# A change to a kernel

A Trainium2 kernel in raw Bass. Each change is traced through the code before it is run; then its result is given, and at the end why.

## The inputs

From the reference program:

~~~python
kernel_name = 'mk_metaformer_d4_conv_nchw256_r2_1d916c'
~~~

The reference program's inputs, by name, type and shape:

~~~text
x: float32 [8, 128, 32, 32]
L0_conv_w_off: float32 [27, 128, 3, 3]
L0_conv_b_off: float32 [27]
L0_conv_w_conv: float32 [128, 1152]
L0_ffn_gate_w: float32 [128, 8]
L0_ffn_gate_b: float32 [8]
L0_ffn_W1: float32 [8, 128, 256]
L0_ffn_b1: float32 [8, 256]
L0_ffn_W2: float32 [8, 256, 128]
L0_ffn_b2: float32 [8, 128]
L1_conv_weight: float32 [128, 128, 3, 3]
L1_conv_bias: float32 [128]
L1_ffn_W_gat: float32 [128, 16]
L1_ffn_att_src: float32 [4, 4]
L1_ffn_att_dst: float32 [4, 4]
L1_ffn_b_gat: float32 [16]
L1_ffn_ln_gamma: float32 [16]
L1_ffn_ln_beta: float32 [16]
L1_ffn_W1: float32 [4, 128, 256]
L1_ffn_b1: float32 [4, 256]
L1_ffn_W2: float32 [4, 256, 128]
L1_ffn_b2: float32 [4, 128]
L1_ffn_edge_index: int32 [2, 524288]
L2_conv_W_in: float32 [128, 512]
L2_conv_conv_w: float32 [256, 1, 4]
L2_conv_conv_b: float32 [256]
L2_conv_W_x: float32 [256, 40]
L2_conv_W_dt: float32 [8, 256]
L2_conv_b_dt: float32 [256]
L2_conv_A_log: float32 [256, 16]
L2_conv_D: float32 [256]
L2_conv_W_out: float32 [256, 128]
L2_ffn_router_w: float32 [8, 128]
L2_ffn_w1: float32 [8, 128, 128]
L2_ffn_b1: float32 [8, 128]
L2_ffn_w2: float32 [8, 128, 128]
L2_ffn_b2: float32 [8, 128]
L3_conv_W: float32 [128, 128, 3, 3]
L3_ffn_gate_w: float32 [128, 8]
L3_ffn_gate_b: float32 [8]
L3_ffn_w1: float32 [8, 128, 512]
L3_ffn_b1: float32 [8, 512]
L3_ffn_w2: float32 [8, 512, 128]
L3_ffn_b2: float32 [8, 128]
~~~

## The kernel

This version passes the check below. Parts that the changes do not touch are left out, as marked.

~~~python
from contextlib import ExitStack
import numpy as np
import concourse.bass as bass
from concourse import mybir
FP32 = mybir.dt.float32
I32 = mybir.dt.int32
U32 = mybir.dt.uint32
BF16 = mybir.dt.bfloat16
ALU = mybir.AluOpType
ACT = mybir.ActivationFunctionType
AX = mybir.AxisListType
P = 128
IMAGES, SIDE = 8, 32
POS = SIDE * SIDE
# ... lines 15 to 17 left out
TILES = TOKENS // P
# ... lines 19 to 30 left out
class Core:
# ... lines 32 to 48 left out
    def image(self, b):
# ... lines 50 to 74 left out
def layernorm(K, tag, eps, padded):
# ... lines 76 to 80 left out
    def view(i, h):
        if padded:
            return K.image(i)[:, 1 + 16 * h:17 + 16 * h, 1:1 + SIDE]
# ... lines 84 to 141 left out
def conv_taps(pe, K, i, h, out, weights):
    for t in range(TAPS):
        ky, kx = t // 3, t % 3
        rhs = K.image(i)[:, 16 * h + ky:16 * h + ky + 16, kx:kx + SIDE]
# ... lines 146 to 208 left out
def deformable(K, tag):
# ... lines 210 to 220 left out
    with ExitStack() as ctx:
        sb = lambda n, shape: ctx.enter_context(nc.sbuf_tensor(f"{tag}_{n}", shape, FP32))
# ... lines 223 to 232 left out
        with nc.Block() as block:
# ... lines 234 to 240 left out
            def _(pe):
                pe.wait_ge(loaded, 96)
                pe.sem_inc(used, 2)
                with pe.Fori(0, IMAGES) as i:
# ... lines 245 to 247 left out
                    for h in range(2):
                        for t in range(TAPS):
                            rhs = K.image(i)[:, 16 * h + t // 3:16 * h + t // 3 + 16, t % 3:t % 3 + SIDE]
# ... lines 251 to 279 left out
            def _(act):
                act.wait_ge(loaded, 96)
                act.sem_inc(abs_done, 2)
                with act.Fori(0, IMAGES) as i:
                    for k in range(ZN):
                        c, j = k // ZS, k % ZS
                        act.wait_ge(z_made, i * ZN + k + 1)
                        act.copy(z[:, c, j * ZW:(j + 1) * ZW], z_bank[k % 4][:, 0:ZW]).then_inc(z_copied, 1)
# ... lines 288 to 297 left out
            def _(dve):
# ... lines 299 to 304 left out
                with dve.Fori(0, IMAGES) as i:
                    link = Link(dve, chain, i * 2 * STEPS)
                    dve.tensor_copy(img[:, :].rearrange("p (y x) -> p y x", x=SIDE), K.image(i)[:, 1:1 + SIDE, 1:1 + SIDE]).then_inc(img_ready, 1)
# ... lines 308 to 331 left out
def moe(K, tag, E, F, kind, names):
# ... lines 333 to 338 left out
    with ExitStack() as ctx:
        sb = lambda n, shape, dt=FP32: ctx.enter_context(nc.sbuf_tensor(f"{tag}_{n}", shape, dt))
        gT = sb("gT", [E, TOKENS])
        L = sb("L", [P, TILES, E])
        with ExitStack() as inner:
# ... lines 344 to 347 left out
            hotT = sc("hotT", [E, TOKENS]) if kind == "first" else None
            zero = sc("zero", [E, 1]) if kind == "first" else None
# ... lines 350 to 352 left out
            turns = [(L, gT)] + ([(hot1, hotT)] if kind == "first" else [])
            with nc.Block() as block:
# ... lines 355 to 379 left out
                def _(act):
# ... lines 381 to 383 left out
                    for _, dst in turns:
                        for g in range(BLOCKS):
                            act.wait_ge(turned, n + 1)
                            act.copy(dst[:, g * BLK:(g + 1) * BLK], K.bank[1 + n % 2][0:E, :]).then_inc(copied, 1)
                            n += 1
                @block.vector
                def _(dve):
# ... lines 391 to 407 left out
                    else:
# ... lines 409 to 422 left out
                        if kind == "first":
# ... lines 424 to 437 left out
                    if kind == "first":
# ... lines 439 to 453 left out
        with nc.Block() as block:
# ... lines 455 to 463 left out
                with pe.Fori(0, IMAGES) as i:
                    for h in range(2):
                        n = i * 2 + h
                        cols = bass.ds(i * POS + h * BLK, BLK)
                        pe.wait_ge(added, n + 1)
                        for k in range(STEPS + LAG):
                            if k < STEPS:
                                e = k // C
                                if k % C == 0 and e >= 3:
                                    pe.wait_ge(hid_gated, n * STEPS + (e - 2) * C)
                                pe.matmul(h_bank[k % 3][:, :], w1[:, e, (k % C) * P:(k % C + 1) * P], K.pad[:, cols], start=True, stop=True).then_inc(hid_ready, 1)
                                if k % C == 0:
                                    pe.matmul(gate_bank[e % 3][:, :], K.ident[0:E, e:e + 1].broadcast_to([E, P]), gT[:, cols], start=True, stop=True).then_inc(gate_spread, 1)
                            if k >= LAG:
                                j = k - LAG
                                pe.wait_ge(hid_gated, n * STEPS + j + 1)
                                pe.matmul(y_bank[h][:, :], w2[:, j, :], hg[j % 3][:, :], start=(j == 0), stop=False)
                        pe.matmul(y_bank[h][:, :], b2[:, :], gT[:, cols], start=False, stop=True).then_inc(y_ready, 1)
            @block.scalar
            def _(act):
                act.wait_ge(wload, 64)
                with act.Fori(0, IMAGES) as i:
                    for h in range(2):
                        n = i * 2 + h
                        for k in range(STEPS):
                            act.wait_ge(hid_ready, n * STEPS + k + 1)
                            act.activation(hid[k % 3][:, :], h_bank[k % 3][:, :], ACT.Relu if kind == "first" else ACT.Gelu, bias=b1[:, k:k + 1]).then_inc(act_done, 1)
            @block.vector
            def _(dve):
                dve.sem_inc(added, 2)
                with dve.Fori(0, IMAGES) as i:
                    for h in range(2):
                        n = i * 2 + h
                        for k in range(STEPS):
                            e = k // C
                            dve.wait_ge(gate_spread, n * E + e + 1)
                            dve.wait_ge(act_done, n * STEPS + k + 1)
                            dve.tensor_tensor(hg[k % 3][:, :], hid[k % 3][:, :], gate_bank[e % 3][:, :], ALU.mult).then_inc(hid_gated, 1)
                        dve.wait_ge(y_ready, n + 1)
                        blk = K.x[:, bass.ds(i * POS + h * BLK, BLK)]
                        if kind == "first":
                            link = Link(dve, ychain, n * 7, apart=True)
                            y = y_bank[h][:, :]
                            clean, tested, other = [f[:, :] for f in fix]
                            dve.wait_ge(added, n + 2)
                            link(dve.tensor_copy(other, y))
                            link(dve.tensor_tensor(tested, other, other, ALU.is_equal))
                            link(dve.tensor_scalar(other, y, -1e4, 1e4, ALU.max, ALU.min))
                            link(dve.memset(clean, 0.0))
                            link(dve.copy_predicated(clean, tested.bitcast(U32), other))
                            link(dve.tensor_scalar(tested, y, 0.0, 0.0, ALU.mult, ALU.is_equal))
                            link(dve.copy_predicated(clean, tested.bitcast(U32), y))
                            dve.tensor_tensor(blk, blk, clean, ALU.add).then_inc(added, 1)
                            continue
                        if kind == "norm2":
                            link = Link(dve, ychain, n)
                            link(dve.tensor_tensor(blk, blk, K.pad[:, bass.ds(i * POS + h * BLK, BLK)], ALU.add))
                        dve.tensor_tensor(blk, blk, y_bank[h][:, :], ALU.add).then_inc(added, 1)
D_INNER, D_STATE, D_CONV, DT_RANK = 256, 16, 4, 8
HALVES = D_INNER // P
DIRECTIONS = 4
DT_ROWS = 96
def flipped(t, d):
    g = t.rearrange("p (y x) -> p y x", x=SIDE)
    if d == 0:
        return g
    if d == 1:
        return g[:, :, ::-1]
    return g[:, ::-1, :] if d == 2 else g[:, ::-1, ::-1]
def state_space(K, tag):
    nc, a = K.nc, K.a
    sem = lambda name: K.sem(f"{tag}_{name}")
    EXP_AND_LN = "natural_log_exp_and_others"
    STEPS, STATES_AHEAD, RING = HALVES * D_STATE, 2, 4
    loaded, const_ready, chain_v, chain_a = sem("loaded"), sem("const_ready"), sem("chain_vector"), sem("chain_act")
    made, freed = sem("shared_bank_made"), sem("shared_bank_freed")
    xm_ready, first_tap, conv_done, xs_ready = sem("xm_ready"), sem("first_tap"), sem("conv_done"), sem("xs_ready")
    low_ready, coarse_ready, rest_ready, finer_ready, split_done = sem("low_ready"), sem("coarse_ready"), sem("rest_ready"), sem("finer_ready"), sem("split_done")
    log_ready, dt_ready, prepared, sg_ready = sem("log_ready"), sem("dt_ready"), sem("prepared"), sem("sg_ready")
    b_ready, c_spread, decay_ready = sem("b_ready"), sem("c_spread"), sem("decay_ready")
# ... lines 544 to 550 stand in the diff
    for d in range(DIRECTIONS):
        for k in range(STEPS):
            if k % HALVES == 0 and not (d == DIRECTIONS - 1 and k == STEPS - HALVES):
                use[d, k] = len(use)
            for name, at in list(PREP.items()) + (list(PREP_IMAGE.items()) if d == DIRECTIONS - 1 else []):
                if at == k:
                    use[d, name] = len(use)
    use[DIRECTIONS - 1, "out"] = len(use)
    use[DIRECTIONS - 1, STEPS - HALVES] = len(use)
    PER_IMAGE = len(use)
    with ExitStack() as ctx:
        sb = lambda n, shape, dt=FP32: ctx.enter_context(nc.sbuf_tensor(f"{tag}_{n}", shape, dt))
        w_in, w_x, w_dt, w_out = sb("w_in", [P, 2 * D_INNER]), sb("w_x", [P, HALVES, DT_ROWS + DT_RANK]), sb("w_dt", [DT_ROWS + DT_RANK, D_INNER]), sb("w_out", [P, HALVES, P])
        conv_w, conv_b, b_dt, dd = sb("conv_w", [P, HALVES, D_CONV]), sb("conv_b", [P, HALVES]), sb("b_dt", [P, HALVES]), sb("d", [P, HALVES])
        decay_rate = sb("decay_rate", [P, HALVES, D_STATE])
        pick = sb("pick", [3 * 32, 32], BF16)
        xm, xp = sb("xm", [P, HALVES, POS]), sb("xp", [P, D_CONV - 1 + POS])
        xs, dt, dtx = [[sb(f"{n}{j}", [P, HALVES, POS]) for j in range(2)] for n in ("xs", "dt", "dtx")]
        rest, coarse = sb("rest", [DT_ROWS + DT_RANK, POS]), sb("coarse", [3 * 32, POS], BF16)
        parts = [sb(f"parts{j}", [3 * 32, POS], BF16) for j in range(2)]
        decay, b_all = [[sb(f"{n}{j}", [P, POS]) for j in range(2)] for n in ("decay", "b_all")]
        st = [sb(f"state{j}", [P, POS]) for j in range(RING)]
        out = [sb(f"weighted{j}", [P, POS]) for j in range(2)]
        y, sg = sb("y", [P, HALVES, POS]), sb("sg", [P, HALVES, POS])
        bank, c_bank, y_bank = K.pair[0], K.pair[1], K.pair[2:4]
        def both(pe, to, rows, pieces):
            for half in range(2):
                cols = slice(half * BLK, (half + 1) * BLK)
                for n, (w, rhs) in enumerate(pieces):
                    last = pe.matmul(to[rows, cols], w, rhs(half), start=(n == 0), stop=(n == len(pieces) - 1))
            return last
        with nc.Block() as block:
            @block.sync
            def _(sp):
                for to, src in ((w_in[:, :], "L2_conv_W_in"), (w_x[:, :, :], "L2_conv_W_x"), (w_dt[DT_ROWS:DT_ROWS + DT_RANK, :], "L2_conv_W_dt"), (w_out[:, :, :], "L2_conv_W_out"),
                                (conv_w[:, :, :], "L2_conv_conv_w"), (conv_b[:, :], "L2_conv_conv_b"), (b_dt[:, :], "L2_conv_b_dt"), (dd[:, :], "L2_conv_D"), (decay_rate[:, :, :], "L2_conv_A_log")):
                    sp.dma_start(to, a[src]).then_inc(loaded, 16)
            @block.gpsimd
            def _(pool):
                pool.memset(xp[:, 0:D_CONV - 1], 0.0).then_inc(const_ready, 1)
                pool.sem_inc(fed, RING)
                def dt_x(q, j, h):
                    pool.wait_ge(dt_ready, q * HALVES + h + 1)
                    pool.nop(nofuse=True)
                    pool.tensor_tensor(dtx[j][:, h, :], dt[j][:, h, :], xs[j][:, h, :], ALU.mult).then_inc(prepared, 1)
                dt_x(0, 0, 0)
                dt_x(0, 0, 1)
                with pool.Fori(0, IMAGES) as i:
                    for d in range(DIRECTIONS):
                        g, j = i * DIRECTIONS + d, d % 2
                        pool.wait_ge(prepared, (g + 1) * HALVES)
                        for k in range(STEPS):
                            s, h = k // HALVES, k % HALVES
                            pool.wait_ge(b_ready, g * D_STATE + s + 1)
# ... lines 605 to 612 stand in the diff
                pe.wait_ge(const_ready, 5)
                pe.sem_inc(summed, 2)
                def project(which, image, n):
                    pe.wait_ge(freed, n)
                    both(pe, bank, slice(0, P), [(w_in[:, which * P:(which + 1) * P], lambda half: K.pad[:, bass.ds(image * POS + half * BLK, BLK)])]).then_inc(made, 1)
                def rows_of(q, j, n):
                    pe.wait_ge(xs_ready, (q + 1) * HALVES)
                    pe.wait_ge(freed, n)
                    both(pe, bank, slice(0, DT_ROWS + DT_RANK), [(w_x[:, h, :], lambda half, h=h: xs[j][:, h, half * BLK:(half + 1) * BLK]) for h in range(HALVES)]).then_inc(made, 1)
                def dt_of(q, h, n):
                    pe.wait_ge(low_ready, q + 1)
                    pe.wait_ge(freed, n)
                    rows = slice(DT_ROWS, DT_ROWS + DT_RANK)
                    both(pe, bank, slice(0, P), [(w_dt[rows, h * P:(h + 1) * P], lambda half: rest[rows, half * BLK:(half + 1) * BLK])]).then_inc(made, 1)
                def spread(to, j, row):
                    return both(pe, to, slice(0, P), [(pick[:, row:row + 1].broadcast_to([3 * 32, P]), lambda half: parts[j][:, half * BLK:(half + 1) * BLK])])
                def spread_b(q, j, s, n):
                    pe.wait_ge(split_done, q + 1)
                    pe.wait_ge(freed, n)
                    spread(bank, j, s).then_inc(made, 1)
                project(0, 0, ahead["xm0"])
                project(1, 0, ahead["xm1"])
                rows_of(0, 0, ahead["dbl"])
                dt_of(0, 0, ahead["dt0"])
                dt_of(0, 1, ahead["dt1"])
                spread_b(0, 0, 0, ahead["b0"])
                spread_b(0, 0, 1, ahead["b1"])
                with pe.Fori(0, IMAGES) as i:
                    for d in range(DIRECTIONS):
                        g, j, base = i * DIRECTIONS + d, d % 2, i * PER_IMAGE + AHEAD
                        for k in range(STEPS + 1):
                            pe.wait_ge(weighted, g * STEPS + k + RING)
                            if k < STEPS and k % HALVES == 0:
                                spread(c_bank, j, D_STATE + k // HALVES).then_inc(c_spread, 1)
                            if k >= 1:
                                s, h = (k - 1) // HALVES, (k - 1) % HALVES
                                if s == 0:
                                    pe.wait_ge(y_out, g * HALVES + h + 1)
                                for half in range(2):
                                    cols = slice(half * BLK, (half + 1) * BLK)
                                    last = pe.matmul(y_bank[h][:, cols], K.ident[:, :], out[(k - 1) % 2][:, cols], start=(s == 0), stop=(s == D_STATE - 1))
                                last.then_inc(summed, 1)
                            if (d, k) in use and not (d == DIRECTIONS - 1 and k == STEPS - HALVES):
                                s = k // HALVES + STATES_AHEAD
# ... lines 657 to 663 stand in the diff
                            if k == PREP["dt0"]:
                                dt_of(g + 1, 0, base + use[d, "dt0"])
                            if k == PREP["dt1"]:
                                dt_of(g + 1, 1, base + use[d, "dt1"])
                    pe.wait_ge(y_gated, i + 2)
                    last_d = DIRECTIONS - 1
                    pe.wait_ge(freed, base + use[last_d, "out"])
                    both(pe, bank, slice(0, P), [(w_out[:, h, :], lambda half, h=h: y[:, h, half * BLK:(half + 1) * BLK]) for h in range(HALVES)]).then_inc(made, 1)
                    spread_b(i * DIRECTIONS + DIRECTIONS, 0, 1, base + use[last_d, STEPS - HALVES])
            @block.scalar
            def _(act):
                act.wait_ge(loaded, 16 * 9)
                act.activation(decay_rate[:, :, :], decay_rate[:, :, :], ACT.Exp).then_inc(chain_a, 1)
                act.wait_ge(chain_a, 1)
                act.mul(decay_rate[:, :, :], decay_rate[:, :, :], -1.0).then_inc(chain_a, 1)
                act.wait_ge(chain_a, 2)
                act.wait_ge(const_ready, 5)
                PER_SEQ = 2 + 3 * HALVES
                at = lambda q, n: q * PER_SEQ + 2 + n
                def link(ins, n):
                    ins.then_inc(chain_a, 1)
                    act.wait_ge(chain_a, n)
                def take_xm(h, image, n):
                    act.wait_ge(made, n + 1)
# ... lines 688 to 697 stand in the diff
                    for h in range(HALVES):
                        act.wait_ge(conv_done, q * HALVES + h + 1)
                        act.activation(xs[j][:, h, :], xs[j][:, h, :], ACT.Silu, bias=conv_b[:, h:h + 1]).then_inc(xs_ready, 1)
                    act.preload_act_table_set(EXP_AND_LN)
                def take_rows(q, j, n, first=False):
                    act.wait_ge(made, n + 1)
                    if not first:
                        act.wait_ge(split_done, q)
# ... lines 706 to 714 stand in the diff
                def take_dt(q, j, h, n):
                    act.wait_ge(made, n + 1)
# ... lines 717 to 722 stand in the diff
                def take_b(q, s, n):
                    act.wait_ge(made, n + 1)
                    act.wait_ge(fed, q * STEPS + s * HALVES + 2)
                    act.copy(b_all[s % 2][:, :], bank[:, :]).then_inc(b_ready, 1)
                    act.wait_ge(b_ready, q * D_STATE + s + 1)
# ... lines 728 to 740 stand in the diff
                        g, j, base = i * DIRECTIONS + d, d % 2, i * PER_IMAGE + AHEAD
                        act.wait_ge(dt_ready, (g + 1) * HALVES)
                        for k in range(STEPS):
                            s, h = k // HALVES, k % HALVES
                            act.wait_ge(scanned, g * STEPS + k + 1)
                            act.activation(decay[k % 2][:, :], dt[j][:, h, :], ACT.Exp, scale=decay_rate[:, h, s:s + 1]).then_inc(decay_ready, 1)
                            if h == 0:
                                if k >= HALVES:
                                    n = base + use[d, k - HALVES]
                                else:
                                    n = base + use[d - 1, STEPS - HALVES] if d else base - 1
                                q = (s + 1) // D_STATE
                                take_b(g + q, (s + 1) % D_STATE, n)
                            if d == DIRECTIONS - 1 and k - 2 in (PREP_IMAGE["gate0"], PREP_IMAGE["gate1"]):
                                hh = (k - 2 - PREP_IMAGE["gate0"]) // 2
                                act.wait_ge(made, base + use[d, f"gate{hh}"] + 1)
                                act.wait_ge(y_gated, i + 1)
                                act.activation(sg[:, hh, :], bank[:, :], ACT.Silu).then_inc(sg_ready, 1)
                                act.preload_act_table_set(EXP_AND_LN)
                                act.wait_ge(sg_ready, i * HALVES + hh + 1)
                                act.sem_inc(freed, 1)
# ... lines 762 to 770 stand in the diff
                            if k == PREP["dbl"] + 4:
                                split_rest(g + 1, 1 - j)
# ... lines 773 to 778 stand in the diff
                for m in range(3):
                    dve.tensor_copy(pick[32 * m:32 * m + 32, :], K.ident[32 * m:32 * m + 32, 32 * m:32 * m + 32]).then_inc(const_ready, 1)
                dve.memset(K.pad[:, TOKENS:TOKENS + POS], 0.0).then_inc(const_ready, 1)
                dve.sem_inc(scanned, 2)
                dve.sem_inc(weighted, RING)
                dve.sem_inc(y_out, 2)
                dve.sem_inc(y_gated, 1)
                dve.wait_ge(loaded, 16 * 9)
                dve.wait_ge(const_ready, 5)
                def conv(q, j, h):
                    m = q * HALVES + h
                    dve.wait_ge(first_tap, m + 1)
                    link = Link(dve, chain_v, m * (TAPS_LEFT - 1))
                    for t in range(1, D_CONV):
                        ins = dve.scalar_tensor_tensor(xs[j][:, h, :], xp[:, t:t + POS], conv_w[:, h, t:t + 1], xs[j][:, h, :], ALU.mult, ALU.add)
                        if t < D_CONV - 1:
                            link(ins)
                    ins.then_inc(conv_done, 1)
                def leave_rest(q):
                    dve.wait_ge(coarse_ready, q + 1)
                    dve.tensor_tensor(rest[0:96, :], rest[0:96, :], coarse[:, :], ALU.subtract).then_inc(rest_ready, 1)
                def last_part(q, j):
                    dve.wait_ge(finer_ready, q + 1)
                    dve.tensor_tensor(parts[j][64:96, :], rest[64:96, :], coarse[64:96, :], ALU.subtract).then_inc(split_done, 1)
                def dt_half(q, j, h):
                    dve.wait_ge(log_ready, q * HALVES + h + 1)
                    dve.tensor_tensor(dt[j][:, h, :], dt[j][:, h, :], dtx[j][:, h, :], ALU.add).then_inc(dt_ready, 1)
                def take_y(i, d, h):
                    g, j = i * DIRECTIONS + d, d % 2
                    dve.wait_ge(summed, g * STEPS + STEPS - HALVES + h + 1 + 2)
                    to = flipped(y[:, h, :], d)
                    grid = lambda t: t.rearrange("p (y x) -> p y x", x=SIDE)
                    if d == 0:
                        dve.scalar_tensor_tensor(to, grid(xs[j][:, h, :]), dd[:, h:h + 1], grid(y_bank[h][:, :]), ALU.mult, ALU.add).then_inc(y_out, 1)
                    else:
                        dve.scalar_tensor_tensor(xs[j][:, h, :], xs[j][:, h, :], dd[:, h:h + 1], y_bank[h][:, :], ALU.mult, ALU.add).then_inc(added, 1)
                        dve.wait_ge(added, i * (HALVES * (DIRECTIONS - 1)) + (d - 1) * HALVES + h + 1)
                        dve.tensor_tensor(to, to, grid(xs[j][:, h, :]), ALU.add).then_inc(y_out, 1)
                conv(0, 0, 0)
                conv(0, 0, 1)
                leave_rest(0)
                last_part(0, 0)
                dt_half(0, 0, 0)
                dt_half(0, 0, 1)
                with dve.Fori(0, IMAGES) as i:
                    for d in range(DIRECTIONS):
                        g, j = i * DIRECTIONS + d, d % 2
                        for k in range(STEPS + 1):
                            if k < STEPS:
                                dve.wait_ge(decay_ready, g * STEPS + k + 1)
                                dve.wait_ge(fed, g * STEPS + k + 1 + RING)
                                dve.tensor_tensor_scan(st[k % RING][:, :], decay[k % 2][:, :], st[k % RING][:, :], 0.0, ALU.mult, ALU.add).then_inc(scanned, 1)
                            if d > 0 and k in (1, 2):
                                take_y(i, d - 1, k - 1)
                            if k >= 1:
                                s = (k - 1) // HALVES
                                dve.wait_ge(c_spread, g * D_STATE + s + 1)
# ... lines 836 to 849 stand in the diff
                    dve.wait_ge(y_out, (i + 1) * DIRECTIONS * HALVES + 2)
                    dve.tensor_tensor(y[:, :, :], y[:, :, :], sg[:, :, :], ALU.mult).then_inc(y_gated, 1)
                    dve.wait_ge(made, i * PER_IMAGE + AHEAD + use[DIRECTIONS - 1, "out"] + 1)
                    blk = K.x[:, bass.ds(i * POS, POS)]
                    dve.scalar_tensor_tensor(blk, bank[:, :], 1.0 / DIRECTIONS, blk, ALU.mult, ALU.add).then_inc(freed, 1)
EDGES = 524288
LANE = 128
CHUNK = P * LANE
EC = EDGES // CHUNK
RUNS = EDGES // LANE
COLS = EDGES // P
HEADS, EXPERTS1 = 4, 4
ROW = HEADS * (1 + EXPERTS1)
STATE = HEADS * (2 + EXPERTS1)
NODE_BITS, EDGE_BITS, LANE_BITS = 13, 19, 7
KEY_BASE = 0x20000000
SCAT_SKIP = 1 << 22
def sort_plan():
    plan = []
    for k in range(1, EDGE_BITS + 1):
        if k == LANE_BITS:
            plan.append(("sign", "N", 0, 0, k))
        if k > LANE_BITS:
            plan.append(("turn", "T", 0, 0, k))
            plan += [("stage", "T", j - LANE_BITS, k - LANE_BITS if k < EDGE_BITS else None, k) for j in range(k - 1, LANE_BITS - 1, -1)]
            plan.append(("turn", "N", 0, 0, k))
        for j in range(min(k, LANE_BITS) - 1, -1, -1):
            bit = k if k < LANE_BITS else None if k < 2 * LANE_BITS or k == EDGE_BITS else k - LANE_BITS
            plan.append(("stage", "N", j, bit, k))
    return plan
def compare(dve, src, dst, bit, direction):
    low = 1 << bit
    if direction is None:
        a, b = [t.rearrange("p (m h l) -> p m h l", h=2, l=low) for t in (src, dst)]
        dve.tensor_tensor(b[:, :, 0, :], a[:, :, 0, :], a[:, :, 1, :], ALU.min)
        return dve.tensor_tensor(b[:, :, 1, :], a[:, :, 0, :], a[:, :, 1, :], ALU.max)
    mid = 1 << (direction - 1 - bit)
    a, b = [t.rearrange("p (o d m h l) -> p o d m h l", d=2, m=mid, h=2, l=low) for t in (src, dst)]
    for d in range(2):
        x, z = a[:, :, d, :, 0, :], a[:, :, d, :, 1, :]
        dve.tensor_tensor(b[:, :, d, :, 0, :], x, z, ALU.max if d else ALU.min)
        last = dve.tensor_tensor(b[:, :, d, :, 1, :], x, z, ALU.min if d else ALU.max)
    return last
def sort_edges(K, tag, keys, tables):
    nc, a = K.nc, K.a
    sem = lambda name: K.sem(f"{tag}_{name}")
    loaded, steps, turned, moved = sem("edges_loaded"), sem("steps"), sem("turned"), sem("moved")
    zeros_made, cleared = sem("zeros_made"), sem("tables_cleared")
    plan = sort_plan()
    with ExitStack() as ctx:
        raw = [ctx.enter_context(nc.sbuf_tensor(f"{tag}_raw{j}", [P, COLS], I32)) for j in range(2)]
        sign = ctx.enter_context(nc.sbuf_tensor(f"{tag}_sign", [P, LANE_BITS], FP32))
        ZERO_ROWS = 64
        zeros = ctx.enter_context(nc.sbuf_tensor(f"{tag}_zeros", [P, ZERO_ROWS * max(t.shape[1] for t in tables)], FP32))
        PREP = 9
        with nc.Block() as block:
            @block.sync
            def _(sp):
                for j in range(2):
                    sp.dma_start(raw[j][:, :], a["L1_ffn_edge_index"][j].rearrange("(p f) -> p f", p=P)).then_inc(loaded, 16)
                sp.dma_start(sign[:, :], a["sort_sign"]).then_inc(loaded, 16)
                sp.wait_ge(zeros_made, 1)
                for table in tables:
                    n, width = EDGES // P // ZERO_ROWS, ZERO_ROWS * table.shape[1]
                    sp.dma_start(table.rearrange("(p n e) f -> p n (e f)", p=P, n=n), zeros[:, 0:width].unsqueeze(1).broadcast_to([P, n, width])).then_inc(cleared, 16)
                sp.wait_ge(cleared, 16 * len(tables))
            @block.gpsimd
            def _(pool):
                pool.memset(zeros[:, :], 0.0).then_inc(zeros_made, 1)
            @block.tensor
            def _(pe):
                n, cur, turns = PREP, 0, 0
                for what, layout, bit, direction, k in plan:
                    if what == "turn":
                        pe.wait_ge(steps, n)
                        if turns:
                            pe.wait_ge(moved, 2 * turns)
                        for q in range(4):
                            for c in range(8):
                                at = (8 * q + c) * P
# ... lines 930 to 934 left out
            def move(eng, scalar, layout, k, q, dst):
                out, src = dst[:, q * 8 * P:(q + 1) * 8 * P], K.pair[q][:, :]
                if layout == "T" and LANE_BITS <= k - 1 < 2 * LANE_BITS:
                    low = 1 << (k - 1 - LANE_BITS)
                    o, s = [t.rearrange("p (m d l) -> p m d l", d=2, l=low) for t in (out, src)]
                    if scalar:
                        eng.copy(o[:, :, 0, :], s[:, :, 0, :])
# ... lines 942 to 947 left out
                return eng.copy(out, src) if scalar else eng.tensor_copy(out, src)
# ... lines 949 to 991 left out
def graph_attention(K, tag):
# ... lines 993 to 998 left out
    with ExitStack() as ctx:
        sb = lambda n, shape, dt=FP32: ctx.enter_context(nc.sbuf_tensor(f"{tag}_{n}", shape, dt))
        count, first, end = sb("count", [P, TILES]), sb("first", [P, TILES]), sb("end", [P, TILES])
# ... lines 1002 to 1004 left out
        with ExitStack() as outer:
            src_idx = outer.enter_context(nc.sbuf_tensor(f"{tag}_src_idx", [P, EC + 2, LANE], I32))
            dstf = outer.enter_context(nc.sbuf_tensor(f"{tag}_dstf", [P, EC + 2, LANE], FP32))
            with ExitStack() as inner:
                keys = [inner.enter_context(nc.sbuf_tensor(f"{tag}_keys{j}", [P, COLS], FP32)) for j in range(2)]
                at = sort_edges(K, tag + "s", keys, (dst_at_start, edge_rows))
                count_edges(K, tag + "c", keys[at], keys[1 - at], src_idx, dstf, count, first, end, chunks)
            node_tables(K, tag + "t", h, asrc, adst, node_rows, dst_rows)
            place_starts(K, tag + "p", count, first, adst, dst_at_start)
            edge_pass(K, tag + "e", src_idx, dstf, node_rows, dst_rows, dst_at_start, edge_rows, runs, chunks)
        join_runs(K, tag + "j", runs, run_rows)
        node_scores(K, tag + "n", count, first, end, h, asrc, adst, edge_rows, run_rows)
# ... lines 1017 to 1020 left out
def count_edges(K, tag, keys, lo, src_idx, dstf, count, first, end, chunks):
# ... lines 1022 to 1028 left out
    with ExitStack() as ctx:
        sb = lambda n, shape, dt=FP32: ctx.enter_context(nc.sbuf_tensor(f"{tag}_{n}", shape, dt))
# ... lines 1031 to 1036 left out
        with nc.Block() as block:
# ... lines 1038 to 1060 left out
            def _(dve):
# ... lines 1062 to 1106 left out
                link(dve.tensor_tensor_scan(first[:, :], total[:, :], zero[:, :], 0.0, ALU.add, ALU.add))
                link(dve.tensor_tensor(first[:, :], first[:, :], total[:, :], ALU.subtract))
                link(dve.tensor_tensor(first[:, :], first[:, :], K.bank[2][:, 0:TILES], ALU.add))
                link(dve.tensor_tensor(end[:, :], first[:, :], count[:, :], ALU.add))
def node_tables(K, tag, h, asrc, adst, node_rows, dst_rows):
# ... lines 1112 to 1115 left out
    with ExitStack() as ctx:
        sb = lambda n, shape, dt=FP32: ctx.enter_context(nc.sbuf_tensor(f"{tag}_{n}", shape, dt))
# ... lines 1118 to 1146 left out
def place_starts(K, tag, count, first, adst, dst_at_start):
# ... lines 1148 to 1150 left out
    with ExitStack() as ctx:
        t = ctx.enter_context(nc.sbuf_tensor(f"{tag}_t", [P, TILES], FP32))
        idx = ctx.enter_context(nc.sbuf_tensor(f"{tag}_idx", [P, TILES], I32))
        with nc.Block() as block:
            @block.vector
            def _(dve):
                link = Link(dve, chain)
                link(dve.tensor_scalar(t[:, :], count[:, :], 0.0, float(SCAT_SKIP), ALU.is_equal, ALU.mult))
                link(dve.tensor_tensor(idx[:, :], t[:, :], first[:, :], ALU.add))
# ... lines 1160 to 1166 left out
def edge_pass(K, tag, src_idx, dstf, node_rows, dst_rows, dst_at_start, edge_rows, runs, chunks):
# ... lines 1168 to 1172 left out
    with ExitStack() as ctx:
        sb = lambda n, shape, dt=FP32: ctx.enter_context(nc.sbuf_tensor(f"{tag}_{n}", shape, dt))
# ... lines 1175 to 1291 left out
def join_runs(K, tag, runs, run_rows):
# ... lines 1293 to 1296 left out
    with ExitStack() as ctx:
# ... lines 1298 to 1301 left out
        with nc.Block() as block:
# ... lines 1303 to 1322 left out
            def _(act):
                n = 0
                for s in range(4):
                    for q in range(GROUPS):
                        act.wait_ge(turned, n + 1)
                        act.copy(t[s][:, q * 8 * P:(q + 1) * 8 * P], K.pair[n % 4][0:ROW, :]).then_inc(taken, 1)
# ... lines 1329 to 1360 left out
def node_scores(K, tag, count, first, end, h, asrc, adst, edge_rows, run_rows):
# ... lines 1362 to 1366 left out
    with ExitStack() as ctx:
        sb = lambda n, shape, dt=FP32: ctx.enter_context(nc.sbuf_tensor(f"{tag}_{n}", shape, dt))
# ... lines 1369 to 1375 left out
        with nc.Block() as block:
# ... lines 1377 to 1394 left out
            def _(dve):
# ... lines 1396 to 1401 left out
                link(dve.scalar_tensor_tensor(has_c[:, :], run_f[:, :], float(LANE), first[:, :], ALU.mult, ALU.is_gt))
# ... lines 1403 to 1445 left out
def metaformer(nc, a, stages=None):
    with ExitStack() as ctx:
        K = Core(nc, a, ctx)
        start(K)
        run = {
# ... lines 1451 to 1461 left out
            "l3f": lambda: (layernorm(K, "l3t", 1e-5, False),
                            moe(K, "l3f", 8, 512, "first", ("L3_ffn_w1", "L3_ffn_b1", "L3_ffn_w2", "L3_ffn_b2", "L3_ffn_gate_w", "L3_ffn_gate_b"))),
# ... lines 1464 to 1468 left out
def layouts(v):
# ... lines 1470 to 1491 left out
    for n in ("L2_conv_conv_b", "L2_conv_b_dt", "L2_conv_D"):
        out[n] = inner(v[n])[:, :, 0].copy()
    out["L1_ffn_att"] = np.broadcast_to(np.stack([v["L1_ffn_att_src"].reshape(-1), v["L1_ffn_att_dst"].reshape(-1)]), (P, 2, 16)).copy()
    out["L1_ffn_gat"] = np.broadcast_to(np.stack([v["L1_ffn_b_gat"], v["L1_ffn_ln_gamma"], v["L1_ffn_ln_beta"]]), (P, 3, 16)).copy()
    out["sort_sign"] = (1.0 - 2.0 * ((np.arange(P)[:, None] >> np.arange(LANE_BITS)) & 1)).astype(f32)
    out["column_number"] = np.broadcast_to(np.arange(P, dtype=f32), (P, P)).copy()
# ... lines 1498 to 1502 left out
    for n in ("L0_ffn_gate_b", "L3_ffn_gate_b"):
        out[n] = np.broadcast_to(v[n], (P, v[n].size)).copy()
    out["identity"] = np.eye(P, dtype=f32)
    for e in (4, 8):
        out[f"index{e}"] = np.broadcast_to(np.arange(e, dtype=f32) - 64, (P, TILES, e)).copy()
# ... lines 1508 to 1518 left out
~~~

## The check

Each version is built for the chip and then run in the instruction-level simulator with its race detector on. The run must end, and the outputs must be finite and agree with the reference within bounds. A version can fail by a data race, a semaphore race, a deadlock, NaN or inf, wrong values, a read of memory that it has not written, or a refusal by the build. The simulator fills memory that was never written with NaN and refuses most reads of bytes that still belong to an earlier tile. The race detector takes semaphore waits and drains, with what follows from them, as order. Queue order serves between TensorE's matmuls and transposes, except in the row-tile case below; on another engine it does not order a compute instruction's write after an earlier compute instruction's read, whatever the distance. It also counts as data races, when nothing orders them, two engines on one PSUM bank and 32-partition quadrant, reads included; two matmuls from different row tiles of one tiling mode into one bank and quadrant; and two Pool instructions in which different Q7 cores both read or both write the same 16 partitions, the cores being counted from each operand's start partition. A wait on an engine's compute instruction covers its earlier compute instructions. Most reads of SBUF or PSUM bytes last written under another tensor's name are refused, padding included.

## Change 1, to the kernel above

~~~diff
--- before.py
+++ after.py
@@ -544,7 +544,7 @@
     fed, scanned, weighted, summed = sem("fed"), sem("scanned"), sem("weighted"), sem("summed")
     y_out, y_gated, added = sem("y_out"), sem("y_gated"), sem("added")
     PREP = {"dbl": 17, "dt0": 21, "dt1": 23}
-    PREP_IMAGE = {"xm0": 1, "xm1": 3, "gate0": 5, "gate1": 7}
+    PREP_IMAGE = {"xm0": 1, "xm1": 3, "gate0": 9, "gate1": 11}
     ahead = {name: n for n, name in enumerate(("xm0", "xm1", "dbl", "dt0", "dt1", "b0", "b1"))}
     AHEAD = len(ahead)
     use = {}
@@ -605,8 +605,8 @@
                             pool.wait_ge(weighted, g * STEPS + k + 1)
                             pool.nop(nofuse=True)
                             pool.tensor_tensor(st[k % RING][:, :], dtx[j][:, h, :], b_all[s % 2][:, :], ALU.mult).then_inc(fed, 1)
-                            if k in (27, 29):
-                                dt_x(g + 1, 1 - j, (k - 27) // 2)
+                            if k in (28, 30):
+                                dt_x(g + 1, 1 - j, (k - 28) // 2)
             @block.tensor
             def _(pe):
                 pe.wait_ge(loaded, 16 * 9)
@@ -657,7 +657,7 @@
                                 q = s // D_STATE
                                 spread_b(g + q, j if q == 0 else 1 - j, s % D_STATE, base + use[d, k])
                             if d == DIRECTIONS - 1 and k in PREP_IMAGE.values():
-                                name, which, image = {1: ("xm0", 0, i + 1), 3: ("xm1", 1, i + 1), 5: ("gate0", 2, i), 7: ("gate1", 3, i)}[k]
+                                name, which, image = {1: ("xm0", 0, i + 1), 3: ("xm1", 1, i + 1), 9: ("gate0", 2, i), 11: ("gate1", 3, i)}[k]
                                 project(which, image, base + use[d, name])
                             if k == PREP["dbl"]:
                                 rows_of(g + 1, 1 - j, base + use[d, "dbl"])
@@ -688,10 +688,11 @@
                     act.copy(xm[:, h, :], bank[:, :]).then_inc(xm_ready, 1)
                     act.wait_ge(xm_ready, image * HALVES + h + 1)
                     act.sem_inc(freed, 1)
-                def begin_conv(q, d, j, h, first=False):
+                def turn_xm(q, d, h, first=False):
                     if not (first and h == 0):
                         act.wait_ge(conv_done, q * HALVES + h)
                     link(act.copy(xp[:, D_CONV - 1:].rearrange("p (y x) -> p y x", x=SIDE), flipped(xm[:, h, :], d)), at(q, h + 1))
+                def first_product(q, j, h):
                     act.wait_ge(y_out, q * HALVES)
                     act.mul(xs[j][:, h, :], xp[:, 0:POS], conv_w[:, h, 0:1]).then_inc(first_tap, 1)
                 def silu_xs(q, j):
@@ -706,9 +707,9 @@
                     act.copy(rest[:, :], bank[0:DT_ROWS + DT_RANK, :]).then_inc(low_ready, 1)
                     act.wait_ge(low_ready, q + 1)
                     act.sem_inc(freed, 1)
-                    act.copy(parts[j][0:32, :], rest[0:32, :])
                     act.copy(coarse[:, :], rest[0:96, :]).then_inc(coarse_ready, 1)
                 def split_rest(q, j):
+                    act.copy(parts[j][0:32, :], coarse[0:32, :])
                     act.wait_ge(rest_ready, q + 1)
                     act.copy(parts[j][32:64, :], rest[32:64, :])
                     act.copy(coarse[64:96, :], rest[64:96, :]).then_inc(finer_ready, 1)
@@ -717,6 +718,7 @@
                     act.activation(dt[j][:, h, :], bank[:, :], ACT.Relu, bias=b_dt[:, h:h + 1])
                     link(act.activation(dtx[j][:, h, :], bank[:, :], ACT.Abs, bias=b_dt[:, h:h + 1]), at(q, 3 + 3 * h))
                     act.sem_inc(freed, 1)
+                def log_dt(q, j, h):
                     link(act.activation(dtx[j][:, h, :], dtx[j][:, h, :], ACT.Exp, scale=-1.0), at(q, 4 + 3 * h))
                     act.activation(dtx[j][:, h, :], dtx[j][:, h, :], ACT.Ln, bias=1.0).then_inc(log_ready, 1)
                     act.sem_inc(chain_a, 1)
@@ -728,13 +730,15 @@
                     act.sem_inc(freed, 1)
                 take_xm(0, 0, ahead["xm0"])
                 take_xm(1, 0, ahead["xm1"])
-                begin_conv(0, 0, 0, 0, first=True)
-                begin_conv(0, 0, 0, 1, first=True)
+                for h in range(HALVES):
+                    turn_xm(0, 0, h, first=True)
+                    first_product(0, 0, h)
                 silu_xs(0, 0)
                 take_rows(0, 0, ahead["dbl"], first=True)
                 split_rest(0, 0)
-                take_dt(0, 0, 0, ahead["dt0"])
-                take_dt(0, 0, 1, ahead["dt1"])
+                for h in range(HALVES):
+                    take_dt(0, 0, h, ahead[f"dt{h}"])
+                    log_dt(0, 0, h)
                 take_b(0, 0, ahead["b0"])
                 with act.Fori(0, IMAGES) as i:
                     for d in range(DIRECTIONS):
@@ -762,9 +766,11 @@
                             if d == DIRECTIONS - 1 and k - 2 in (PREP_IMAGE["xm0"], PREP_IMAGE["xm1"]):
                                 hh = (k - 2 - PREP_IMAGE["xm0"]) // 2
                                 take_xm(hh, i + 1, base + use[d, f"xm{hh}"])
-                            if k in (6, 12):
-                                begin_conv(g + 1, (d + 1) % DIRECTIONS, 1 - j, (k - 6) // 6)
-                            if k == 16:
+                            if k in (6, 10):
+                                turn_xm(g + 1, (d + 1) % DIRECTIONS, (k - 6) // 4)
+                            if k in (7, 11):
+                                first_product(g + 1, 1 - j, (k - 7) // 4)
+                            if k == 15:
                                 silu_xs(g + 1, 1 - j)
                             if k == PREP["dbl"] + 2:
                                 take_rows(g + 1, 1 - j, base + use[d, "dbl"])
@@ -773,6 +779,8 @@
                             if k in (PREP["dt0"] + 2, PREP["dt1"] + 2):
                                 hh = (k - 2 - PREP["dt0"]) // 2
                                 take_dt(g + 1, 1 - j, hh, base + use[d, f"dt{hh}"])
+                            if k in (24, 26):
+                                log_dt(g + 1, 1 - j, (k - 24) // 2)
             @block.vector
             def _(dve):
                 TAPS_LEFT = D_CONV - 1
@@ -836,14 +844,14 @@
                                 dve.wait_ge(scanned, g * STEPS + k + 2)
                                 dve.wait_ge(summed, g * STEPS + k)
                                 dve.tensor_tensor(out[(k - 1) % 2][:, :], st[(k - 1) % RING][:, :], c_bank[:, :], ALU.mult).then_inc(weighted, 1)
-                            if k in (8, 14):
-                                conv(g + 1, 1 - j, (k - 8) // 6)
+                            if k in (8, 12):
+                                conv(g + 1, 1 - j, (k - 8) // 4)
                             if k == 20:
                                 leave_rest(g + 1)
-                            if k == 22:
+                            if k == 23:
                                 last_part(g + 1, 1 - j)
-                            if k in (25, 27):
-                                dt_half(g + 1, 1 - j, (k - 25) // 2)
+                            if k in (26, 28):
+                                dt_half(g + 1, 1 - j, (k - 26) // 2)
                     for h in range(HALVES):
                         take_y(i, DIRECTIONS - 1, h)
                     dve.wait_ge(sg_ready, (i + 1) * HALVES)
~~~

### Trace

**1. Hunks in order.**
- `PREP_IMAGE`: gate0/gate1 go from 5/7 to 9/11, which renumbers `use`.
- Pool: `dt_x` at k 28/30 instead of 27/29 (`dtx`, `prepared`).
- PE: the project table gets keys 9 and 11 (`bank`, `made`, `freed`).
- ACT: `begin_conv` becomes `turn_xm` (`xp`, `chain_a`) and `first_product` (`xs`, `first_tap`).
- ACT: the `parts[j][0:32]` copy leaves `take_rows`, enters `split_rest`, and now reads `coarse[0:32]`.
- ACT: `take_dt` is cut, with `log_dt` holding Exp, Ln and the third `chain_a` increment.
- ACT prologue is rewritten as loops.
- ACT loop: turn at 6/10, product at 7/11, silu at 15, `log_dt` at 24/26.
- DVE: conv at 8/12, `last_part` at 23, `dt_half` at 26/28.

**2. Shared bank order.** `use` numbers by k, even k for B rows and odd k for the gates. For d = 3 the sequence is b8, gate0(9), b10, gate1(11). ACT takes b8 at k=10, gate0 at k=11 (k-2=9), b10 at k=12, gate1 at k=13. Production and consumption agree. `hh = (k - 2 - 9) // 2` gives 0 and 1.

**3. Can gate0 deadlock?** PE k=9 waits `weighted >= g*32+13`. With the initial 4, that means nine products, so DVE iteration 9. DVE 9 needs the C row of s=4, spread at PE k=8. The project then waits for b8 to be freed at ACT k=10, whose own wait is for scan 8. ACT k=11 waits for the project, while DVE 10 and 11 need decay 10 and 11, both already issued. No cycle.

**4. `xp` and the split convolution.** `turn_xm` h=1 at ACT k=10 waits `conv_done >= q*2+1`, met by the DVE conv at k=8, which needs `first_tap` from ACT k=7. The write over `xp` must also follow ACT's own read in `first_product` h=0. That read increments `first_tap`, conv waits for it, and `conv_done` comes back to ACT, so the write is ordered. The product reads `xp` after the link wait in `turn_xm`. The second conv, at DVE k=12, gets its tap from ACT k=11. Silu at k=15 needs only that conv.

`first_product` for q=g+1 waits `y_out >= 2(g+1)`. Starting from 2, this is `take_y` of sequence g-1, the earlier owner of `xs[1-j]`, done at DVE k=1,2 or at the image's end. The xm takes at k=3,5 precede both turns, and each waits for `xm_ready`.

**5. `chain_a` counts.** PER_SEQ is 8 and two increments precede. Order for one q: turns give 1, 2; `take_dt` 0 gives 3; `log_dt` 0 gives 4 and then 5; `take_dt` 1 gives 6; `log_dt` 1 gives 7 and 8. At k = 6, 10, 23, 24, 25, 26 that is exactly the issue order, and the prologue loop issues the same order. Every wait finds its own increment.

**6. `dt` path.** The Abs link covers the Relu, and `freed` follows the link, so both bank reads are complete. `log_dt` 0 at ACT 24 feeds `dt_half` at DVE 26, and 26 feeds 28. Pool's `dt_x` at 28 and 30 waits for `dt_ready` of DVE 26 and 28. DVE 29 needs Pool 29, which waits behind `dt_x` 0, already satisfiable after DVE 26. The next sequence's `prepared` wait comes after both. Consistent.

**7. The moved `parts` copy: value and readers.** Before, it rounded `rest[0:32]` to BF16; `coarse[0:32]` is that same rounding, and `split_rest` rewrites only `coarse[64:96]`. PE readers wait for `split_done`, which follows `finer_ready`, incremented by an ACT copy issued after the moved one. The partition ranges stay 0:32 on both sides. Values and consumers hold.

**8. Is `coarse` complete when ACT reads it, inside the loop?** The write is `act.copy(coarse[:, :], rest[0:96, :]).then_inc(coarse_ready, 1)` at k=19. The read is `act.copy(parts[j][0:32, :], coarse[0:32, :])` at k=21. At k=20, h is 0, so `take_b` issues a later ACT copy and waits on its `b_ready`. A wait on that later instruction covers the coarse copy, so the loop's pair is ordered.

**9. The same pair in the prologue.** The lines are `take_rows(0, 0, ahead["dbl"], first=True)` followed at once by `split_rest(0, 0)`. The ACT stream becomes:
- copy `rest`, increment `low_ready` to 1
- wait `low_ready >= 1`, increment `freed`
- copy `coarse`, increment `coarse_ready` to 1
- copy `parts[0][0:32]` from `coarse[0:32]`
- wait `rest_ready >= 1`.

Between the coarse write and the read there is no wait. The `low_ready` wait is before the write. The `rest_ready` wait, which through DVE's `coarse_ready` wait would prove the write finished, is after the read. No `take_b` intervenes here.

Could queue order close it? The Trainium skill's Vector engine page says that a same-engine read after write is not made safe by the pipeline flush, and reports stale reads for a ScalarE accumulator output too. The kernel's own `low_ready`, `xm_ready` and `chain_a` waits guard this kind of pair. The old copy read `rest`, covered by `low_ready`; the new source has no such cover. This is an unordered write and read of the bytes of `coarse`, partitions 0-31.

**10. Later `coarse` reuse.** The next `take_rows` waits `split_done`, which follows `finer_ready` and thus the moved copy, so that overwrite is ordered. `last_part` at DVE 23 is before PE k=28, the first spread of the new parts.

**11. Weighing.** The schedule moves close: counts, bank order and circular waits all agree. The remaining fault is the prologue read-after-write on `coarse` on ScalarE. It lies in straight-line code executed once before the image loop and depends on no timing for being unordered. Stale data could reach `parts`, but the detector should meet the missing order first. The forecast is a data race.

Verdict before the run: it fails with a data race (chance of passing: 7 in 100).

### Result

The version failed with a data race.

~~~text
RaceCondition: Single-core race (core 0)
READ(l2c_coarse) without proper synchronization with prior op WRITE(l2c_coarse) which is Activation instruction #2182, but this READ is only synchronized with Activation instructions through #2181.
Prior Instruction I-11296 : ACT TensorCopy out=[dt.bfloat16@l2c_coarse_set:[[1024, 96], [1, 1024]]] in=[dt.float32@l2c_rest_set:[[1024, 96], [1, 1024]]]  update:S[l2c_coarse_ready]++1
Current Instruction I-11297 : ACT TensorCopy out=[dt.bfloat16@l2c_parts0_set:[[1024, 32], [1, 1024]]] in=[dt.bfloat16@l2c_coarse_set:[[1024, 32], [1, 1024]]] 
~~~

## Trying a fix

Step 9 found this fault. I-11296 is the l2c_coarse write, Activation #2182, incrementing coarse_ready; I-11297 is the moved read into l2c_parts0, ordered only through #2181. A wait on coarse_ready inside split_rest supplies the missing order at both calls.

~~~diff
--- before.py
+++ after.py
@@ -710,4 +710,5 @@
                     act.copy(coarse[:, :], rest[0:96, :]).then_inc(coarse_ready, 1)
                 def split_rest(q, j):
+                    act.wait_ge(coarse_ready, q + 1)
                     act.copy(parts[j][0:32, :], coarse[0:32, :])
                     act.wait_ge(rest_ready, q + 1)
~~~

Each take_rows call raises coarse_ready once, so q + 1 names the completed coarse copy both in the prologue and in the loop. The increment stands earlier in the same ACT stream, so the wait cannot deadlock, and no space or count changes. DVE's own wait is unaffected. The remaining risk is a second fault in the shifted schedule that the first message hid; the recounted chain_a, bank and conv_done orders make that unlikely. Chance of passing: 91 in 100.

The patched version passed the check.

The run confirms that the `coarse_ready` wait closes the reported pair; the patched version was not run on a chip. It cures the fault at the true dependency, and the change stays whole. In the loop the wait is redundant, since `take_b` at k=20 already gives that order. The same wait at the end of `take_rows` would also do. The run tested the shifted hunks together, none alone.

## Why change 1 failed

What decides the case is the check's rule that waits and drains make order, while queue order on ScalarE does not. Before the change the copy read `rest[0:32, :]`, which `act.wait_ge(low_ready, q + 1)` covered; the new source lost that cover.

Harm on a chip is unclear (not run). The Vector engine page measures stale same-engine reads for a ScalarE accumulator output used as `scale`, and for a VectorE tail read. The pair here is one full-row ScalarE copy following another, so how far those results reach it is open.

The trace in hindsight. The forecast was right, and step 9 decided it. One slip, without effect: step 4's "Silu at k=15 needs only that conv". `silu_xs` loops over both halves and waits `conv_done` for q*2+1 and q*2+2. The recounts in steps 2, 3, 5 and 6 hold, and so does step 8. The pass of the patched version supports the closures of the bank order, the `chain_a` counts, the gate shift and the `xp` reuse in the simulator. The trace named no second fault, and none showed.

To carry over. When a moved copy also changes its source buffer, find the wait or drain that orders the new source's last write before the copy, even when both are on one engine. Do this separately for the prologue call, where the loop's intervening waits are absent.
